# A change to a kernel

A Trainium2 kernel in raw Bass. Each change is traced through the code before it is run; then its result is given, and at the end why.

## The inputs

The reference program's inputs, by name, type and shape:

~~~text
L0_attn_x: float32 [4, 512, 128]
L0_attn_w_qkv: float32 [384, 128]
L0_attn_b_qkv: float32 [384]
L0_attn_w_out: float32 [128, 128]
L0_attn_b_out: float32 [128]
L0_ffn_Wg: float32 [128, 8]
L0_ffn_W1: float32 [8, 128, 256]
L0_ffn_b1: float32 [8, 256]
L0_ffn_W2: float32 [8, 256, 128]
L0_ffn_b2: float32 [8, 128]
L0_c: float32 [4, 128]
L0_wmod: float32 [128, 768]
L1_attn_Wq: float32 [128, 128]
L1_attn_Wk: float32 [128, 128]
L1_attn_Wv: float32 [128, 128]
L1_attn_Wo: float32 [128, 128]
L1_attn_bo: float32 [128]
L1_attn_betas: float32 [1, 4, 1, 1]
L1_attn_mem: float32 [4, 32, 32]
L1_attn_z: float32 [4, 32, 1]
L1_ffn_Wqkv: float32 [6, 128, 3072]
L1_ffn_q_scale: float32 [6, 64]
L1_ffn_k_scale: float32 [6, 64]
L1_ffn_Wo: float32 [6, 1024, 128]
L1_ffn_ln_g: float32 [6, 128]
L1_ffn_ln_b: float32 [6, 128]
L1_ffn_W1: float32 [6, 128, 682]
L1_ffn_b1: float32 [6, 682]
L1_ffn_W2: float32 [6, 341, 128]
L1_ffn_b2: float32 [6, 128]
L1_c: float32 [4, 128]
L1_wmod: float32 [128, 768]
~~~

## The kernel

This version passes the check below. Parts that the changes do not touch are left out, as marked.

~~~python
import math
from contextlib import ExitStack
import numpy as np
import concourse.bass as bass
from concourse import mybir
F32 = mybir.dt.float32
F32R = mybir.dt.float32r
BF16 = mybir.dt.bfloat16
ALU = mybir.AluOpType
ACT = mybir.ActivationFunctionType
AX = mybir.AxisListType
P = 128
# ... lines 13 to 20 left out
DEPTH, HL, DL, WIN = 6, 16, 64, 32
INNER = HL * DL
PAIRS = HL // 2
# ... lines 24 to 27 left out
G = P // GW
# ... lines 29 to 31 left out
def shape_constants():
# ... lines 33 to 39 left out
    i = (p % WIN)[:, None]
    j = np.arange(2 * WIN)[None, :]
    ok = (i <= j) & (j <= i + WIN)
    first = ok & ~((p[:, None] < WIN) & (j < WIN))
    wmask = np.stack([np.where(ok, 0.0, BIG), np.where(first, 0.0, BIG)], 1).astype(f)
    half = np.arange(0, DL, 2, dtype=f)
    inv_freq = f(1.0) / f(10000.0) ** (half / f(DL))
# ... lines 47 to 49 left out
    base = (half + f(0.4 * DL)) / f(1.4 * DL)
    power = (t - S // 2) / f(WIN // 2)
    sc = base[None, :] ** power[:, None]
    sc = np.concatenate([sc, sc], -1)
    sign = np.where(np.arange(DL) < DL // 2, -1.0, 1.0).astype(f)
# ... lines 55 to 57 left out
    rot = rot.reshape(4, T, P, DL).transpose(2, 0, 1, 3).astype(f)
    rev = np.broadcast_to(np.arange(NE, 0, -1, dtype=f), (P, T, NE))
# ... lines 60 to 63 left out
class Chain:
    def __init__(self, eng, sem, base=0):
        self.eng, self.sem, self.base, self.n = eng, sem, base, 0
    def do(self, ins):
        self.mark(ins)
        self.settle()
    def mark(self, ins):
        ins.then_inc(self.sem, 1)
# ... lines 72 to 80 left out
def build(nc, ins, out):
    ctx = ExitStack()
    with ctx:
        def sb(name, shape, dt=F32):
            return ctx.enter_context(nc.sbuf_tensor(name, shape, dt))
        def here():
            return (nc.sbuf_base + 31) // 32 * 32
        def sem(name):
            return ctx.enter_context(nc.semaphore(name))
# ... lines 90 to 94 left out
        wmask = sb("wmask", [P, 2, 2 * WIN])
        rot = sb("rot", [P, 4, T, DL])
# ... lines 97 to 122 left out
        wo = sb("wo", [P, PAIRS, P])
# ... lines 124 to 126 left out
        qks = sb("qks", [P, 2, DEPTH + 1, DL])
        lcol = sb("lcol", [P, DEPTH, 9])
        rtab = sb("rtab", [P, 4, T, DL])
# ... lines 130 to 183 left out
        setup.at = pt_at
# ... lines 185 to 215 left out
        ss = a.take(2, 2 * HL).rearrange("p k (h u) -> p k h u", u=2)
        rr = a.take(2, HL)
        rl = a.take(2, HL)
        rs = a.take(2, HL)
        Vt = a.take(T, INNER)
        qT = a.take(PAIRS, P)
        kT = a.take(PAIRS, WIN + S)
        Tm = a.take(HL, 2 * WIN)
        E0 = a.take(HL, 2 * WIN)
        mx = a.take(HL)
        sm = a.take(HL)
        ri = a.take(HL)
        PT = a.take(PAIRS, P)
# ... lines 229 to 231 left out
        V2 = slab[:, 0:G * INNER].rearrange("p (b w f) -> p b w f", b=2, w=G)
        Ex = (E0, slab[:, G * INNER:(G + 1) * INNER].rearrange("p (h k) -> p h k", k=2 * WIN))
# ... lines 234 to 238 left out
        oo = ctx.enter_context(nc.psum_tensor("oo", [P, 2, S], F32))
# ... lines 240 to 242 left out
        AUX = oo[:, 1]
# ... lines 244 to 247 left out
        ld_q, ld_k, ld_v, ld_wo, ld_ff = sem("ld_q"), sem("ld_k"), sem("ld_v"), sem("ld_wo"), sem("ld_ff")
# ... lines 249 to 280 left out
        qk_tr, qk_cp, sc_mm, t_sub, e_exp, ri_ok = (
            sem("qk_tr"), sem("qk_cp"), sem("sc_mm"), sem("t_sub"), sem("e_exp"), sem("ri_ok"))
        e_tr, en_ok = sem("e_tr"), sem("en_ok")
# ... lines 284 to 299 left out
        NORM_AT = {n_: i for i, n_ in enumerate(NORMS)}
        ENTERED = {n_: i for i, n_ in enumerate(n_ for n_ in NORMS if n_[0] != "A")}
        NORM_BANKS = {n_: (sc[:, 1], oo[:, 1]) for n_ in NORMS}
        for b_ in range(B):
            NORM_BANKS["A", b_] = (None, AUX)
            NORM_BANKS["D", b_] = (oo[:, 0], oo[:, 1])
# ... lines 306 to 308 left out
        NORM_BANKS["C", 3] = (oo[:, 0], oo[:, 1])
        LN_COLS = {"A": (CA, SA), "B": (CB, SB), "C": (6 + CA, 6 + SA), "D": (6 + CB, 6 + SB)}
        FFB = (oo, tr, oo)
        WOB = (sc[:, 0], oo[:, 1])
        LD_W = (ld_q, ld_k, ld_v)
        LNB_BANKS = (oo[:, 0], tr[:, 0])
# ... lines 315 to 319 left out
        NB = DEPTH * B
        NTILE = NB * T
# ... lines 322 to 336 left out
        TX, TA, TZ, MY, MZ = NTILE - 3, NTILE - 2, NTILE - 1, NB - 2, NB - 1
        LAST_FF = {MY: (pj, tr, pj), MZ: (pj, sc, oo)}
# ... lines 339 to 341 left out
        def _(sp):
            def load(dst, src, late=0):
                sp.dma_start(dst, src, allow_slow_non_contiguous=True).then_inc((ld_const, ld_mid, ld_late)[late], 16)
                N_CONST.append(late)
            x_v = ins["L0_attn_x"].rearrange("b (t p) k -> b p t k", p=P)
            def load_x(b):
                sp.dma_start(rows(b), x_v[b]).then_inc(ld_x[b], 16)
            load(ident[:, :], ins["ident"])
            load_x(0)
            for k in range(2):
                load(cT[:, k, :], ins[f"L{k}_c"].rearrange("b k -> k b"))
            for k in range(2):
                load(wmod[:, k, :], ins[f"L{k}_wmod"])
            load(wnat[:, 0:3, :], ins["L0_attn_w_qkv"].rearrange("(a n) k -> n a k", a=3))
            for k, n in enumerate(("L0_attn_w_out", "L1_attn_Wq", "L1_attn_Wk", "L1_attn_Wv", "L1_attn_Wo")):
                load(wnat[:, 3 + k, :], ins[n])
            load(beta[:, 0, :], ins["L1_attn_betas"].rearrange("a h b c -> (a h b c)").partition_broadcast(P))
            sp.wait_ge(zeroed, 1)
            for j in range(2):
                for c in range(3):
                    load(bst[c * GW:(c + 1) * GW, 0, j, :],
                         ins["L0_attn_b_qkv"][j * P:(j + 1) * P].rearrange("(g r) -> r g", g=G), 1)
            load(bv[:, :], ins["L0_attn_b_qkv"][2 * P:3 * P].partition_broadcast(P), 1)
            load(bout[:, 0:1], ins["L0_attn_b_out"].unsqueeze(1), 1)
            load(bout[:, 1:2], ins["L1_attn_bo"].unsqueeze(1), 1)
            load(hm[:, :], ins["hm"], 1)
            load(alibi, ins["alibi"], 1)
            for b in range(1, B):
                load_x(b)
            load(wg[:, :], ins["L0_ffn_Wg"], 2)
            load(mw1, ins["L0_ffn_W1"].rearrange("e k h -> k e h"), 2)
            load(mw2, ins["L0_ffn_W2"].rearrange("e (c k) n -> k e c n", c=2), 2)
            for c in range(2):
                load(mb1[:, :, c], ins["L0_ffn_b1"][:, c * P:(c + 1) * P].rearrange("e k -> k e"), 2)
            load(mb2[:, :], ins["L0_ffn_b2"], 2)
            load(rev[:, :, :], ins["rev"], 2)
            load(causal, ins["causal"], 2)
            sp.wait_ge(zeroed, 3)
            for h in range(H1):
                load(memz[h * D1:(h + 1) * D1, h * D1:(h + 1) * D1], ins["L1_attn_mem"][h], 2)
                load(memz[h * D1:(h + 1) * D1, P + h:P + h + 1], ins["L1_attn_z"][h], 2)
            load(wmask[:, :, :], ins["wmask"], 2)
            load(rot[:, :, :, :], ins["rot"], 2)
            load(qks[:, 0, 0:DEPTH, :], ins["L1_ffn_q_scale"].partition_broadcast(P), 2)
            load(qks[:, 1, 0:DEPTH, :], ins["L1_ffn_k_scale"].partition_broadcast(P), 2)
            for k, n in enumerate(("L1_ffn_ln_g", "L1_ffn_ln_b", "L1_ffn_b2")):
                load(lcol[:, :, k], ins[n].rearrange("l k -> k l"), 2)
            for k, (o, n) in enumerate(CH):
# ... lines 390 to 396 stand in the diff
                             ins["L1_ffn_Wqkv"][l:l + 1, :, k * INNER:(k + 1) * INNER]
# ... lines 398 to 405 stand in the diff
                             ).then_inc(ld_ff, 16)
                for k, (o, n) in enumerate(CH):
                    sp.dma_start(w2[0:n, k, :],
                                 ins["L1_ffn_W2"][l:l + 1, o:o + n, :].rearrange("a k n -> (a k) n")
                                 ).then_inc(ld_ff, 16)
            def windows(g, t):
                sp.wait_ge(v_cp, g * 2 + 2)
                wait(sp, o_mm, g - 1)
                for u in range(2):
                    f = slice(u * S, (u + 1) * S)
                    for w in range(1, G):
                        sp.dma_start(V2[u * DL:(u + 1) * DL, t % 2, w, :],
                                     Vt[(w - 1) * WIN:(w + 1) * WIN, t, f]).then_inc(v2_in[t % 2], 16)
                    sp.dma_start(V2[u * DL + WIN:(u + 1) * DL, t % 2, 0, :], Vt[0:WIN, t, f]
                                 ).then_inc(v2_in[t % 2], 16)
                    if t > 0:
                        sp.dma_start(V2[u * DL:u * DL + WIN, t % 2, 0, :], Vt[P - WIN:P, t - 1, f]
                                     ).then_inc(v2_in[t % 2], 16)
            def slot(s_):
                l, b, t, g = s_.l, s_.b, s_.t, s_.g
# ... lines 426 to 438 left out
            def gate_spread(b):
                sp.wait_ge(s_ev, b + 1)
                sp.dma_start(gate_mem[b], sT[0:NE, :]).then_inc(gate_out, 16)
                if b == 0:
                    sp.wait_ge(pv_done, B * H0 // 4)
                if b >= 2:
                    sp.wait_ge(m_sc, (b - 1) * NE)
                sp.wait_ge(gate_out, b * 16 + 16)
                for n in range(TURNED, NE):
                    sp.dma_start(gate_rows[:, b % 2, n - TURNED, :], gate_mem[b, n].partition_broadcast(P)
# ... lines 449 to 451 left out
            sp.wait_ge(scores, B * H0 * T + 3 * H1 * T)
            for k in range(3):
                sp.dma_start(wqkv[:, k, :], ins["L1_ffn_Wqkv"][0, :, k * INNER:(k + 1) * INNER]
                             ).then_inc(LD_W[k], 16)
            sp.wait_ge(pv_done, B // 2 * 10)
            wo_weights(0)
            ff_weights(0)
            sp.wait_ge(zeroed, 8)
            run_slots(slot)
            windows(TZ, T - 1)
            out_v = out.rearrange("b (t p) k -> b p t k", p=P)
            for b in range(B):
                sp.wait_ge(f_cp, b + 1)
                sp.dma_start(out_v[b], fout[:, b, :].rearrange("p (t k) -> p t k", k=P)).then_inc(st_out, 16)
            sp.wait_ge(st_out, 16 * B)
# ... lines 467 to 472 left out
        def _(pe):
            def mm(o, l, r, start=True, stop=True, **k):
                return nc.tensor.matmul(o, l, r, start=start, stop=stop, **k)
# ... lines 476 to 504 left out
            for k in range(2):
                for j in range(6):
                    last = mm(pj[:, 0, (6 * k + j) * B:(6 * k + j + 1) * B],
# ... lines 508 to 511 left out
            def stack(k, b, i, bank):
                mm(bank, wst[:, k, i % 2, i // 2, :], H(b)).then_inc(st_mm, 1)
            def value_rows(k, b, bank):
                for t in range(T):
                    last = mm(bank[:, t * P:(t + 1) * P], H(b)[:, t * P:(t + 1) * P], wT[:, 4 * k + 2, :])
# ... lines 517 to 525 left out
            def mem_query(b, bank):
                mm(bank, wT[:, 4, :], H(b)).then_inc(qk_mm, 1)
            def memory(b, banks):
                pe.wait_ge(elu_s, b + 1)
                for t in range(T):
                    last = mm(banks[t // 2][:, (t % 2) * (P + H1):(t % 2 + 1) * (P + H1)],
# ... lines 532 to 541 left out
            def out_project(k, b, bank):
                pe.wait_ge(of_ev, k * B + b + 1)
                mm(bank, wT[:, 4 * k + 3, :], OS[b % 2]).then_inc(prj, 1)
            def group_out(k, g):
                gb = places(k)[3]
                pe.wait_ge(o_copied, gb + g + 1)
                for t in range(T):
                    last = tp(oo[:, 0, t * P:(t + 1) * P], OTs[:, t * P:(t + 1) * P])
# ... lines 550 to 560 left out
            def weigh(k, g, i, lo, hi):
                nh = places(k)[0]
                for j in range(lo, hi):
                    for r in range(4):
                        h, q = 4 * g + r, slice(32 * r, 32 * r + 32)
                        last = mm(oo[q, 0, i * P:(i + 1) * P], VH[(h // nh + k) % 2][:, j, h % nh, :],
                                  PTh[:, h % PTR, BLK[i] + j, :], start=(j == 0), stop=(j == i),
                                  skip_group_check=True)
                if j == T - 1:
                    last.then_inc(pv_done, 1)
            def heads(k, h0, h1, each):
                nh, hb, sbs, gb = places(k)
                for h in range(h0, h1 + 2):
# ... lines 574 to 579 left out
                    for i in range(T):
                        if h < h1:
# ... lines 582 to 586 left out
                            mm(SBANK[n % 3][:, 0:(i + 1) * P], q_[:, i * P:(i + 1) * P],
# ... lines 588 to 612 left out
            def first_layer(h):
# ... lines 614 to 616 left out
                if b < B - 1:
# ... lines 618 to 629 left out
                    for f, i in enumerate(FILL.get(r, ())):
# ... lines 631 to 634 left out
                        stack(0, b + 1, i, oo[:, 0] if f else AUX)
                    if r == 12:
                        pe.wait_ge(o_tok, h // 4 - 1)
                        value_rows(0, b + 1, oo[:, 0])
# ... lines 639 to 656 left out
            def logits(b, bank):
                for t in range(T):
                    last = mm(bank[:, t * NE:(t + 1) * NE], H(b)[:, t * P:(t + 1) * P], wg[:, :])
                last.then_inc(lg_mm, 1)
            def up(j):
                b, n = divmod(j, NE)
                for c in range(2):
                    if j >= 1:
                        pe.wait_ge(m_relu, j * 2 - 1 + c)
                    mm(pj[:, c], mw1[:, n, c * P:(c + 1) * P], H(b)).then_inc(m_h, 1)
            def spread(j):
# ... lines 668 to 672 left out
                for t in range(T):
                    w = GATES[b % 2][:, t * NE + n:t * NE + n + 1].broadcast_to([P, P])
                    last = tp(tr[:, j % 2, t * P:(t + 1) * P], w)
                last.then_inc(m_bc, 1)
            def down(j):
                b, n = divmod(j, NE)
                if n == 0:
# ... lines 680 to 684 left out
                    mm(oo[:, 0], mb2[:, :], sT[0:NE, :], stop=False)
                pe.wait_ge(m_sc, j + 1)
                for c in range(2):
                    last = mm(oo[:, 0], mw2[:, n, c, :], hsc[:, j % 2, c, :], start=False,
                              stop=(n == NE - 1 and c == 1))
                last.then_inc(m_y, 1)
            def beside(b, n):
# ... lines 692 to 707 left out
                if b >= 2:
# ... lines 709 to 711 left out
                    if n == 3:
                        memory(b - 2, (sc[:, 1], oo[:, 1]))
# ... lines 714 to 745 left out
            def second_layer():
# ... lines 747 to 769 left out
                out_turn(1, 1, oo[:, 0])
# ... lines 771 to 774 left out
                out_project(1, 1, oo[:, 0])
# ... lines 776 to 799 left out
                for u in range(2):
                    mm(sc[:, u], ident[:, :], YT[:, 0:S])
# ... lines 802 to 824 left out
            def project(g, t, c):
# ... lines 826 to 829 left out
                x_, w_ = slice(t * P, (t + 1) * P), slice(c % 2 * S, (c % 2 + 1) * S)
                k = c // 2
                mm(pj[:, c % 2], xs_hi[:, x_], w_hi[k][:, w_], stop=False)
                mm(pj[:, c % 2], xs_hi[:, x_], w_lo[:, k, w_], start=False, stop=False)
                mm(pj[:, c % 2], xs_lo[:, x_], w_hi[k][:, w_], start=False).then_inc(pj_mm, 1)
            def turn(g, t, j):
                pe.wait_ge(qk_rdy, g * 2 + j // 2 + 1)
                for u in range(4):
                    pr = 4 * (j % 2) + u
                    last = tp(tr[:, j % 2, u * P:(u + 1) * P], ra[:, t % 2, j // 2, pr * P:(pr + 1) * P])
                last.then_inc(qk_tr, 1)
            def turn_probs(g, j):
                pe.wait_ge(en_ok, g + 1)
                for u in range(4):
                    pr = 4 * j + u
                    last = tp(tr[:, j, u * P:(u + 1) * P], Ex[g % 2][:, 2 * pr:2 * pr + 2, :])
                last.then_inc(e_tr, 1)
            def window_scores(g, t, i):
                pe.wait_ge(qk_cp, g * 4 + 3 + i)
                if i == 0:
                    pe.wait_ge(masked, g + 1)
                for pr in range(4 * i, 4 * i + 4):
                    for u in range(2):
                        d = slice(u * DL, (u + 1) * DL)
                        for w in range(G):
                            last = mm(sc[w * WIN:(w + 1) * WIN, u, pr * 2 * WIN:(pr + 1) * 2 * WIN],
                                      qT[d, pr, w * WIN:(w + 1) * WIN],
                                      kT[d, pr, t * P + w * WIN:t * P + (w + 2) * WIN],
                                      start=False, stop=True, skip_group_check=True)
                if i == 1:
                    last.then_inc(sc_mm, 1)
            def values(g, i):
                n, t = divmod(g, T)
                if i == 0:
                    pe.wait_ge(pt_cp, g * 2 + 2)
# ... lines 865 to 878 stand in the diff
                o, w = CH[k]
                mm(bank[0:w, 0], w1[:, DI + o:DI + o + w], hB)
                mm(bank[0:w, 1], w1[:, o:o + w], hB).then_inc(w1_mm, 1)
            def slot(s_):
                l, b, t, n, g = s_.l, s_.b, s_.t, s_.n, s_.g
                m1, m2 = s_.m1, s_.m2
                def turn_q():
                    for j in range(2):
                        if g >= 2:
                            pe.wait_ge(qk_cp, (g - 2) * 4 + 3 + j)
                        if t == 1 and m2 is not None and j == 0:
                            pe.wait_ge(lnb_out, m2 + 1)
                        if t == 2 and m2 is not None:
                            pe.wait_ge(ff_ev, m2 * FFC + 2)
                        turn(g - 1, t - 1, j)
                def turn_k():
                    for j in range(2):
                        if g >= 3:
                            pe.wait_ge(pt_cp, (g - 3) * 2 + j + 1)
                        else:
# ... lines 899 to 915 left out
                def wo_half(m, i):
                    pe.wait_ge(o_cp, (m * T + 2 + 2 * i) * 2)
                    half = slice(i * (S // 2), (i + 1) * (S // 2))
                    for p_ in range(PAIRS):
                        last = mm(WOB[i][:, half], wo[:, p_, :], oT[:, p_, half], start=(p_ == 0),
                                  stop=(p_ == PAIRS - 1))
                    if i == 0:
                        last = mm(sc[:, 0, S // 2:S], w_hi[0][:, 0:P], xs_hi[:, 0:S // 2], start=False,
                                  skip_group_check=True)
                    last.then_inc(wo_mm, 1)
                def ff_down(m):
                    pe.wait_ge(ff_ev, m * FFC + 3)
                    for k, (o, w) in enumerate(CH):
                        last = mm(oo[:, 0], w2[0:w, k, :], fa[0:w, k, :], start=(k == 0), stop=(k == FFC - 1))
                    last.then_inc(w2_mm, 1)
                if b == 0 and t == 0:
                    pe.wait_ge(wl_ok[0], l + 1)
                if t < 2:
                    pe.wait_ge(xs_l, n * 2 + t + 1)
                project(g, t, 0)
                project(g, t, 1)
                if g > 0:
                    crossing(g, 1)
                if t == 1 and m2 is not None:
                    pe.wait_ge(o_cp, (g - 3) * 2)
                    pe.wait_ge(lnb_out, m2 + 1)
                    if b == 2:
                        pe.wait_ge(ld_ff, l * 64 + 64)
                    ff_up(m2, 0, FFB[0])
                if t == 3 and m1 is not None:
                    wo_half(m1, 1)
                if g >= 1:
# ... lines 948 to 954 stand in the diff
                    pe.wait_ge(o_cp, (g - 3) * 2)
                    ff_down(m2)
                if b == 0 and t == 0:
                    pe.wait_ge(wl_ok[1], l + 1)
                project(g, t, 2)
                if g == 0:
                    crossing(g, 1)
                if g >= 3:
                    probs()
                project(g, t, 3)
                crossing(g, 2)
                if g >= 3:
                    banks_free()
                    values(g - 3, 0)
                if g >= 1:
                    turn_k()
                if g >= 3:
                    values(g - 3, 1)
                if t == 0 and m2 is not None:
                    pe.wait_ge(qk_cp, (g - 1) * 4 + 3)
# ... lines 975 to 1001 left out
            def last_out_project(i):
                half = slice(i * (S // 2), (i + 1) * (S // 2))
                for p_ in range(PAIRS):
                    last = mm(WOB[i][:, half], wo[:, p_, :], oT[:, p_, half], start=(p_ == 0),
                              stop=(p_ == PAIRS - 1))
                last.then_inc(wo_mm, 1)
            def last_down(m):
                for k, (o, w) in enumerate(CH):
                    pe.wait_ge(ff_ev, m * FFC + max(k, 1) + 1)
                    last = mm(LAST_DOWN[m], w2[0:w, k, :], fa[0:w, k, :], start=(k == 0), stop=(k == FFC - 1))
                last.then_inc(w2_mm, 1)
            def drain():
                for j in range(2):
                    pe.wait_ge(qk_cp, (TZ - 1) * 4 + 3 + j)
                    turn(TZ, T - 1, j)
                for j in range(2):
                    pe.wait_ge(qk_cp, TZ * 4 + j + 1)
# ... lines 1019 to 1021 left out
                for j in range(2):
                    pe.wait_ge(pt_cp, TX * 2 + j + 1)
                    turn(TZ, T - 1, 2 + j)
                values(TX, 1)
                pe.wait_ge(qk_cp, TZ * 4 + 3)
                norm_back(LNB, LNB_BANKS[1], MY)
                window_scores(TZ, T - 1, 0)
                window_scores(TZ, T - 1, 1)
                pe.wait_ge(lnb_out, MY + 1)
                for j in range(2):
                    turn_probs(TA, j)
                pe.wait_ge(v_cp, TZ * 2 + 2)
                ff_up(MY, 0, LAST_FF[MY][0])
                values(TA, 0)
                values(TA, 1)
                pe.wait_ge(t_sub, TZ + 1)
                pe.wait_ge(o_cp, TA * 2)
                last_out_project(0)
                final(0)
                for j in range(2):
                    pe.wait_ge(pt_cp, TA * 2 + j + 1)
                    turn_probs(TZ, j)
                values(TZ, 0)
                values(TZ, 1)
# ... lines 1046 to 1054 left out
                norm_in(LNB, oo[:, 0], xsF)
# ... lines 1056 to 1066 left out
        def _(ve):
# ... lines 1068 to 1078 left out
            def ln_apply(sems, bank, k):
                ve.wait_ge(sems[2], k + 1)
                for t in range(T):
                    last = v.tensor_scalar(xn[:, t, :], bank[:, t * P:(t + 1) * P], mv[:, t, 0:1],
                                           rstd[:, t:t + 1], ALU.subtract, ALU.mult)
# ... lines 1084 to 1104 left out
            v.tensor_tensor(cw[:, 2], cw[:, 0], cT[:, :, :], ALU.mult).then_inc(silu_d, 1)
            ch.do(v.tensor_scalar(beta[:, 2, :], beta[:, 1, :], 1.0, None, ALU.add))
            ch.do(v.reciprocal(beta[:, 1, :], beta[:, 2, :]))
            ch.do(v.tensor_scalar(beta[:, 2, :], beta[:, 1, :], -1.0, 1.0, ALU.mult, ALU.add))
# ... lines 1109 to 1113 left out
            for k in range(2):
                for j in range(2):
                    for c in range(3):
                        v.tensor_scalar(wst[:, k, j, :, c * GW:(c + 1) * GW],
                                        wT[:, 4 * k + j, :].rearrange("p (g r) -> p g r", r=GW),
                                        1 / math.sqrt(D0) if k == 0 and j == 0 else 1.0, None, ALU.mult)
# ... lines 1120 to 1123 left out
            ch.do(v.tensor_scalar(bst[:, 0, 0, :], bst[:, 0, 0, :], 1 / math.sqrt(D0), None, ALU.mult))
# ... lines 1125 to 1130 left out
            for j in (GA, GB, 6 + GA, 6 + GB):
                ins_ = v.tensor_scalar(gsgn[:, :, j], modT[:, :, j], 0.0, 2.0, ALU.is_ge, ALU.mult)
            ch.do(ins_)
            for j in (GA, GB, 6 + GA, 6 + GB):
                ins_ = v.tensor_scalar(gneg[:, :, j], modT[:, :, j], -1.0, 0.25, ALU.mult, ALU.max)
# ... lines 1136 to 1139 left out
            for j in (GA, GB, 6 + GA, 6 + GB):
                ins_ = v.scalar_tensor_tensor(out=modT[:, :, j], in0=gsgn[:, :, j], scalar=-1.0,
                                              in1=modT[:, :, j], op0=ALU.add, op1=ALU.mult)
            ch.do(ins_)
            ve.sem_inc(mod_ok, 1)
            def low(k, b, i, bank):
                g_, j = i // 2, i % 2
                q = slice((j + 1) * GW, (j + 2) * GW)
# ... lines 1148 to 1173 left out
            def memory(b, banks):
# ... lines 1175 to 1180 left out
                ch.do(v.tensor_tensor(den, den, beta[:, 1, :].unsqueeze(1).broadcast_to([P, T, H1]),
                                      ALU.mult))
                for t in range(T):
                    z = (t % 2) * (P + H1)
                    ins_ = v.tensor_tensor(
                        AM(b)[:, t, :].rearrange("p (h d) -> p h d", d=D1),
                        banks[t // 2][:, z:z + P].rearrange("p (h d) -> p h d", d=D1),
                        den[:, t, :].unsqueeze(2).broadcast_to([P, H1, D1]), ALU.mult)
                ins_.then_inc(am_ok, 1)
            def mix(b):
# ... lines 1191 to 1193 left out
                for t in range(T):
                    ins_ = v.tensor_tensor(o[:, t], o[:, t],
                                           beta[:, 2, :].unsqueeze(2).broadcast_to([P, H1, D1]), ALU.mult)
                ch.do(ins_)
                v.tensor_tensor(o_, o_, AM(b), ALU.add).then_inc(mixed, 1)
            def add_out(k, b, bank):
                ve.wait_ge(prj, k * B + b + 1)
                g_ = 6 * k + GA
                ch.do(v.tensor_scalar(tmp[:, :], bank, bout[:, k:k + 1], modT[:, b, g_:g_ + 1],
                                      ALU.add, ALU.mult))
                v.tensor_tensor(X(b), X(b), tmp[:, :], ALU.add).then_inc(x_add, 1)
            def group_out(k, g):
# ... lines 1206 to 1208 left out
                s_ = slice(4 * g % (2 * H0), 4 * g % (2 * H0) + 4)
                ve.wait_ge(o_tr, gb + g + 1)
                o = OT(k, b).rearrange("p t (h d) -> p t h d", d=d)[:, :, gl:gl + 4, :]
                i_ = oo[:, 0].rearrange("p (t h d) -> p t h d", t=T, d=PADH)
# ... lines 1213 to 1216 left out
                for t in range(T):
                    last = v.tensor_tensor(o[:, t], i_[:, t, :, 0:d], rinv[:, s_, t].unsqueeze(2)
                                           .broadcast_to([P, 4, d]), ALU.mult)
# ... lines 1220 to 1256 left out
            def first_layer(h):
# ... lines 1258 to 1260 left out
                if b < B - 1:
# ... lines 1262 to 1264 left out
                    for f, i in enumerate(FILL.get(r, ())):
                        low(0, b + 1, i, oo[:, 0] if f else AUX)
                    if r == 12:
                        value_rows(0, b + 1, oo[:, 0])
# ... lines 1269 to 1284 left out
            def wide(k):
                return rs4[:, k].unsqueeze(2).broadcast_to([P, T, NE])
# ... lines 1287 to 1291 left out
            def route_sum(b):
# ... lines 1293 to 1295 left out
                ch.do(v.tensor_tensor(R[2], R[1], wide(2), ALU.mult))
            def pick(src, m, eq, key, first, s):
                ch.do(v.tensor_reduce(rs4[:, m], R[src], AX.X, ALU.max))
                ch.do(v.tensor_tensor(R[eq], R[src], wide(m), ALU.is_equal))
                ch.do(v.tensor_tensor(R[key], R[eq], rev[:, :, :], ALU.mult))
                ch.do(v.tensor_reduce(rs4[:, s], R[key], AX.X, ALU.max))
                ch.do(v.tensor_tensor(R[first], rev[:, :, :], wide(s), ALU.is_equal))
            def route_pick(b, n):
                if n == 0:
                    pick(2, 3, 3, 4, 5, 0)
                else:
                    ch.do(v.scalar_tensor_tensor(out=R[6], in0=R[5], scalar=-2.0, in1=R[2], op0=ALU.mult,
                                                 op1=ALU.add))
                    pick(6, 4, 7, 8, 9, 1)
            def route_out(b):
# ... lines 1311 to 1313 left out
                ch.do(v.tensor_tensor(R[10], R[10], R[2], ALU.mult))
                v.tensor_tensor(R[11 + b % 2], R[10], wide(5), ALU.mult).then_inc(routed, 1)
            def add_experts(b):
                ve.wait_ge(m_y, (b + 1) * NE)
                ch.do(v.tensor_scalar(tmp[:, :], oo[:, 0], modT[:, b, GB:GB + 1], None, ALU.mult))
                v.tensor_tensor(X(b), X(b), tmp[:, :], ALU.add).then_inc(x_add, 1)
            def experts():
                for j in range(NE * B):
# ... lines 1322 to 1337 left out
                    v.tensor_tensor(hsc[:, j % 2], hes[:, j % 2], gate.unsqueeze(1).broadcast_to([P, 2, S]),
                                    ALU.mult).then_inc(m_sc, 1)
# ... lines 1340 to 1345 left out
                    if b >= 2:
# ... lines 1347 to 1350 left out
                        if n == 3:
                            memory(b - 2, (sc[:, 1], oo[:, 1]))
# ... lines 1353 to 1369 left out
            def second_layer():
# ... lines 1371 to 1389 left out
                add_out(1, 1, oo[:, 0])
# ... lines 1391 to 1423 left out
            def table_rows(l, dst):
                for k in range(2):
                    qv = qks[:, k, l:l + 1, :]
                    v.tensor_tensor(dst[:, 2 * k], rot[:, 2 * k], qv.broadcast_to([P, T, DL]), ALU.mult)
                    for u in range(2):
                        h_ = slice(u * DL // 2, (u + 1) * DL // 2)
                        o_ = slice((1 - u) * DL // 2, (2 - u) * DL // 2)
                        last = v.tensor_tensor(dst[:, 2 * k + 1, :, h_], rot[:, 2 * k + 1, :, h_],
                                               qks[:, k, l:l + 1, o_].broadcast_to([P, T, DL // 2]),
                                               ALU.mult)
# ... lines 1434 to 1441 left out
            def rotate(g, t, c):
# ... lines 1443 to 1445 left out
                src = pj[:, c % 2].rearrange("p (h u d) -> p h u d", u=2, d=DL // 2)
                tc_ = rtab[:, 2 * k, t, :].rearrange("p (u d) -> p u d", u=2)
                ts_ = rtab[:, 2 * k + 1, t, :].rearrange("p (u d) -> p u d", u=2)
                wide = [P, PAIRS, 2, DL // 2]
                co = slice(hf * S, (hf + 1) * S)
                v.tensor_tensor(ra[:, t % 2, k, co].rearrange("p (h u d) -> p h u d", u=2, d=DL // 2), src,
                                tc_.unsqueeze(1).broadcast_to(wide), ALU.mult)
                v.tensor_tensor(rb[:, k, co].rearrange("p (h u d) -> p h u d", u=2, d=DL // 2),
                                src[:, :, ::-1, :], ts_.unsqueeze(1).broadcast_to(wide), ALU.mult
                                ).then_inc(rot_ev, 1)
            def lengths(g, c):
                k, hf = c // 2, c % 2
                v.tensor_reduce(ss[:, k, hf * PAIRS:(hf + 1) * PAIRS, 0],
                                sq[:, c % 2].rearrange("p (h d) -> p h d", d=DL), AX.X, ALU.add
                                ).then_inc(ss_ok, 1)
            def clamp(g, k):
                ve.wait_ge(ss_ok, g * 4 + 2 * k + 2)
                wait(ve, qk_rdy, g * 2 - 2 + k + 1)
                v.tensor_reduce(rr[:, k, :], ss[:, k, :, :], AX.X, ALU.max).then_inc(r_ok, 1)
            def soft1(g):
                ve.wait_ge(sc_mm, g + 1)
                s_v = sc[:, :, :].rearrange("p u (a b) -> p (u a) b", b=2 * WIN)
                v.tensor_reduce(mx, s_v, AX.X, ALU.max).then_inc(mx_ok, 1)
                ve.wait_ge(mx_ok, g + 1)
                v.tensor_tensor(Tm.rearrange("p (a u) b -> p u a b", u=2),
                                sc[:, :, :].rearrange("p u (a b) -> p u a b", b=2 * WIN),
                                mx.rearrange("p (u a) -> p u a", u=2).unsqueeze(3)
                                .broadcast_to([P, 2, PAIRS, 2 * WIN]), ALU.subtract).then_inc(t_sub, 1)
            def sums(g):
                ve.wait_ge(e_exp, g + 1)
                wait(ve, en_ok, g)
# ... lines 1477 to 1482 stand in the diff
            def tables(l):
                wait(ve, tab_ok, l * 2)
                table_rows(l, rnext).then_inc(tabs, 1)
            def ff_gate(m, k, bank):
                w = CH[k][1]
                ve.wait_ge(gelu_ev, m * FFC + k + 1)
                v.scalar_tensor_tensor(out=fa[0:w, k, :], in0=bank[0:w, 1], scalar=lcol[0:w, m // B, 3 + k:4 + k],
                                       in1=ge[0:w, k, :], op0=ALU.add, op1=ALU.mult).then_inc(ff_ev, 1)
            def add_attention(m, i):
                at = m % B * S + i * (S // 2)
                half = YT[:, at:at + S // 2]
                ve.wait_ge(wo_mm, m * 2 + i + 1)
                v.tensor_tensor(half, WOB[i][:, i * (S // 2):(i + 1) * (S // 2)], half, ALU.add
                                ).then_inc(y_att, 1)
            def add_ff(m, bank):
                y = YT[:, m % B * S:m % B * S + S]
                ve.wait_ge(w2_mm, m + 1)
                v.scalar_tensor_tensor(out=y, in0=bank, scalar=lcol[:, m // B, 2:3], in1=y,
                                       op0=ALU.add, op1=ALU.add).then_inc(y_ff, 1)
            def slot(s_):
# ... lines 1503 to 1516 left out
                if g == 0:
                    crossing(g, 2)
                lengths(g, 1)
                if g > 0:
                    crossing(g, 2)
                if t == 1 and m1 is not None:
                    add_attention(m1, 0)
                if t == 2 and m2 is not None:
                    add_ff(m2, oo[:, 0])
                if t == 3 and m1 is not None:
                    add_attention(m1, 1)
                if g >= 2:
                    sums(g - 2)
                if b == 0 and t == 0:
                    ve.wait_ge(tab_ok, l * 2 + 2)
                wait(ve, qk_tr, (g - 2) * 4 + 4)
                rotate(g, t, 2)
                if g == 0:
                    ve.wait_ge(zeroed, 10)
                clamp(g, 0)
# ... lines 1537 to 1542 stand in the diff
                    tables(l + 1)
                lengths(g, 3)
                clamp(g, 1)
                crossing(g, 4)
                if t == 1 and m2 is not None:
                    ff_gate(m2, 1, FFB[1])
                    ff_gate(m2, 2, FFB[2])
                if t == 3 and m1 is not None:
                    ln_stats(LNB, LNB_BANKS[0], m1, m1)
                if g >= 1:
                    soft1(g - 1)
            ve.sem_inc(y_ff, 1)
            def final_sum(b):
                if b == 0:
                    ve.wait_ge(sum_ok, NTILE * 2)
                ve.wait_ge(y_ff, (DEPTH - 1) * B + b + 2)
                v.scalar_tensor_tensor(out=fin[:, b, :], in0=YT[:, b * S:(b + 1) * S],
                                       scalar=modT[:, b, 6 + GB:7 + GB], in1=XT[:, b * S:(b + 1) * S],
                                       op0=ALU.mult, op1=ALU.add).then_inc(x_fin, 1)
            def final_copy(b):
                ve.wait_ge(f_tr, b + 1)
                v.tensor_copy(fout[:, b, :], LAST_TURN[b]).then_inc(f_cp, 1)
            def drain():
# ... lines 1566 to 1575 stand in the diff
                add_attention(MZ, 1)
                ff_gate(MY, 2, LAST_FF[MY][2])
                final_copy(1)
                add_ff(MY, LAST_DOWN[MY])
                ln_stats(LNB, oo[:, 0], MZ, MZ)
                ln_apply(LNB, oo[:, 0], MZ)
                final_sum(2)
                for k in range(FFC):
                    ff_gate(MZ, k, LAST_FF[MZ][k])
                final_copy(2)
                add_ff(MZ, LAST_DOWN[MZ])
                final_sum(3)
                final_copy(3)
            run_slots(slot)
            drain()
        @block.scalar
        def _(ac):
            def act(o, i, f, **k):
                return nc.scalar.activation(o, i, f, **k)
            def log_exp_tables():
                nc.scalar.add_instruction(mybir.InstLoadActFuncSet(
                    name=nc.get_next_instruction_name(), act_func_set_id=LOG_EXP, ins=[], outs=[]))
# ... lines 1598 to 1626 left out
            def group_out(k, g):
# ... lines 1628 to 1631 left out
                act(OTs, oo[:, 0], ACT.Copy).then_inc(o_copied, 1)
# ... lines 1633 to 1658 left out
            def first_layer(h):
# ... lines 1660 to 1662 left out
                if b < B - 1:
                    if r == 2:
                        norm_end("A", b + 1)
                    for f, i in enumerate(FILL.get(r, ())):
                        high(0, b + 1, i, oo[:, 0] if f else AUX)
# ... lines 1668 to 1702 left out
            def second_layer():
# ... lines 1704 to 1713 left out
                out_copy(1, 1, oo[:, 0])
# ... lines 1715 to 1743 left out
            def shifted(dst, y, lo, hi):
                act(dst[0:hp, lo:hi], y[0:hp, lo:hi], ACT.Copy)
                a_ = max(lo, 1)
                return act(dst[hp:P, a_:hi], y[hp:P, a_ - 1:hi - 1], ACT.Copy)
# ... lines 1748 to 1765 left out
            def copy_v(g, t, c):
                ac.wait_ge(pj_mm, g * 6 + c + 5)
                act(Vt[:, t, :].rearrange("p (u a d) -> p a u d", u=2, d=DL)[:, 4 * c:4 * c + 4],
                    pj[:, c].rearrange("p (a u d) -> p a u d", u=2, d=DL), ACT.Copy).then_inc(v_cp, 1)
# ... lines 1770 to 1774 left out
            def take_qk_part(g, t, j):
                ac.wait_ge(qk_tr, g * 4 + j + 1)
                src = tr[:, j % 2].rearrange("p (a b) -> p a b", b=P)
                pr = slice(4 * (j % 2), 4 * (j % 2) + 4)
                dst = qT[:, pr, :] if j < 2 else kT[:, pr, WIN + t * P:WIN + (t + 1) * P]
                act(dst, src, ACT.Copy).then_inc(qk_cp, 1)
            def mask(g, t):
                wait(ac, t_sub, g)
                act(sc[:, :, :].rearrange("p u (a b) -> p (u a) b", b=2 * WIN),
                    wmask[:, 1 if t == 0 else 0, :].unsqueeze(1).broadcast_to([P, HL, 2 * WIN]), ACT.Copy
                    ).then_inc(masked, 1)
            def take_probs(g, j):
# ... lines 1787 to 1789 left out
                act(PT[:, 4 * j:4 * j + 4, :], tr[:, j].rearrange("p (a b) -> p a b", b=P), ACT.Copy
                    ).then_inc(pt_cp, 1)
            def take_out(g, j):
# ... lines 1793 to 1799 left out
                act(oT[:, 4 * j:4 * j + 4, t * P:(t + 1) * P], oo[:, j].rearrange("p (a b) -> p a b", b=P),
# ... lines 1801 to 1805 left out
            def weigh_scores(g):
                ac.wait_ge(t_sub, g + 1)
                wait(ac, e_tr, (g - 1) * 2)
                act(Ex[g % 2], Tm, ACT.Exp, scale=8.0).then_inc(e_exp, 1)
# ... lines 1810 to 1883 left out
            def drain():
                for j in range(2):
                    take_qk_part(TZ, T - 1, j)
                weigh_scores(TA)
                for j in range(2):
                    take_probs(TX, j)
                mask(TZ, T - 1)
                for j in range(2):
                    take_qk_part(TZ, T - 1, 2 + j)
# ... lines 1893 to 1895 left out
                for j in range(2):
                    take_probs(TA, j)
                weigh_scores(TZ)
                gelu(MY, 0, LAST_FF[MY][0])
                take_out(TA, 0)
                take_out(TA, 1)
                for j in range(2):
                    take_probs(TZ, j)
                gelu(MY, 1, LAST_FF[MY][1])
                take_out(TZ, 0)
                take_out(TZ, 1)
# ... lines 1907 to 1915 left out
        def _(gp):
            p_ = nc.gpsimd
            ch = Chain(gp, pool_c)
            p_.memset(bst[:, :, :, :], 0.0).then_inc(zeroed, 1)
            p_.memset(memz[:, :], 0.0).then_inc(zeroed, 1)
            p_.memset(lcol[:, :, :], 0.0).then_inc(zeroed, 1)
            ch.do(p_.memset(half_neg[:, :], -0.5))
            def power(sems, k):
                gp.wait_ge(sems[7], k + 1)
                p_.tensor_scalar(rstd[:, :], mv[:, :, 1], 1.0, EPS, ALU.mult, ALU.add).then_inc(sems[1], 1)
                gp.wait_ge(sems[1], k + 1)
                p_.tensor_tensor(rstd[:, :], rstd[:, :], half_neg[:, 0:T], ALU.pow).then_inc(sems[2], 1)
            def mask_heads():
                for h in range(B * H0):
# ... lines 1930 to 1935 left out
                    gp.wait_ge(st_lo, made(0, b) + 2 * g_ + 1)
                    if h >= 2:
                        gp.wait_ge(scores, (h - 1) * T)
                    p_.tensor_scalar(Qm[:, h % 2, :], QS[b % 2][:, g_, :], hm[:, hl % (H0 // G):hl % (H0 // G) + 1],
                                     1.0, ALU.mult, ALU.mult).then_inc(q_masked, 1)
            power(LNA, 0)
            gp.wait_ge(ld_mid, n_mid)
            mask_heads()
            for area in (xs_hi[:, 0:1].bitcast(F32), xs_lo[:, 0:1].bitcast(F32), xsF[:, 0:1],
                         qks[:, :, DEPTH, :]):
                p_.memset(area, 0.0).then_inc(zeroed, 1)
            for i in range(NORM_AT["B", B - 1], len(NORMS) - 2):
                power(LNA, i)
            gp.wait_ge(scores, B * (H0 + H1) * T)
            p_.memset(V2, 0.0).then_inc(zeroed, 1)
            def add_parts(g, t, k):
                gp.wait_ge(rot_ev, g * 4 + 2 * k + 2)
                r_ = ra[:, t % 2, k, :]
                p_.tensor_tensor(r_, r_, rb[:, k, :], ALU.add).then_inc(sum_ok, 1)
            def newton(g, k):
                gp.wait_ge(pow_ok, g * 2 + k + 1)
                p_.tensor_tensor(rl[:, k, :], rs[:, k, :], rs[:, k, :], ALU.mult).then_inc(newt, 1)
                gp.wait_ge(newt, g * 8 + 4 * k + 1)
                p_.tensor_tensor(rl[:, k, :], rl[:, k, :], rr[:, k, :], ALU.mult).then_inc(newt, 1)
                gp.wait_ge(newt, g * 8 + 4 * k + 2)
                p_.tensor_scalar(rl[:, k, :], rl[:, k, :], -0.5, 1.5, ALU.mult, ALU.add).then_inc(newt, 1)
                gp.wait_ge(newt, g * 8 + 4 * k + 3)
                p_.tensor_tensor(rs[:, k, :], rs[:, k, :], rl[:, k, :], ALU.mult).then_inc(newt, 1)
            def scaled(g, t, k):
                gp.wait_ge(sum_ok, g * 2 + k + 1)
                gp.wait_ge(newt, g * 8 + 4 * k + 4)
                r3 = ra[:, t % 2, k, :].rearrange("p (h d) -> p h d", d=DL)
                p_.tensor_tensor(r3, r3, rs[:, k, :].unsqueeze(2).broadcast_to([P, HL, DL]), ALU.mult
                                 ).then_inc(qk_rdy, 1)
            def low_half(k, y, lo, hi):
                gp.wait_ge(xs_h, k)
                hp = P // 2
                p_.tensor_tensor(xs_lo[0:hp, lo:hi], y[0:hp, lo:hi], xs_hi[0:hp, lo:hi], ALU.subtract
                                 ).then_inc(xs_m, 1)
                gp.wait_ge(xs_m, k)
                a_ = max(lo, 1)
                p_.tensor_tensor(xs_lo[hp:P, a_:hi], y[hp:P, a_ - 1:hi - 1], xs_hi[hp:P, a_:hi], ALU.subtract
                                 ).then_inc(xs_l, 1)
                gp.wait_ge(xs_l, k)
# ... lines 1980 to 1990 stand in the diff
                if s_.ahead is not None and b == B - 1 and t == T - 1:
# ... lines 1992 to 1999 stand in the diff
                newton(g, 0)
                if t == 0:
                    low_half(n * 2 + 2, YT[:, s_.y0:s_.y0 + S], P, S)
                scaled(g, t, 0)
                if s_.ahead is not None and t == 2:
                    low_half(n * 2 + 3, YT[:, s_.ahead:s_.ahead + S], 0, P)
                newton(g, 1)
                if t == 3 and s_.m1 is not None:
                    power(LNB, s_.m1)
                scaled(g, t, 1)
            weights_low(0, 0)
            gp.wait_ge(wl_ok[0], 1)
            low_half(1, YT[:, 0:S], 0, P)
            gp.wait_ge(pv_done, B // 2 * 10)
# ... lines 2014 to 2021 stand in the diff
        'L1_attn_Wv', 'L1_attn_Wo', 'L1_attn_bo', 'L1_attn_betas', 'L1_attn_mem', 'L1_attn_z',
        'L1_ffn_Wqkv', 'L1_ffn_q_scale', 'L1_ffn_k_scale', 'L1_ffn_Wo', 'L1_ffn_ln_g', 'L1_ffn_ln_b',
        'L1_ffn_W1', 'L1_ffn_b1', 'L1_ffn_W2', 'L1_ffn_b2', 'L1_c', 'L1_wmod']
def kernel(**inputs):
    import concourse.bacc as _bacc
    from concourse.bass_utils import run_bass_kernel_spmd as _run
    nc = _bacc.Bacc("TRN2", target_bir_lowering=False, num_devices=1)
    arrays, aps = {}, {}
    for name, a in [(n, inputs[n]) for n in _INS] + list(shape_constants().items()):
        a = np.ascontiguousarray(a)
        arrays[f"in_{name}"] = a
        aps[name] = nc.dram_tensor(f"in_{name}", a.shape, mybir.dt.from_np(a.dtype), kind="ExternalInput").ap()
    out = nc.dram_tensor("out_x", (B, S, P), F32, kind="ExternalOutput").ap()
    build(nc, aps, out)
    r = _run(nc, [arrays], core_ids=[0])
    return r.results[0]["out_x"]
~~~

## The check

Each version is built for the chip and then run in the instruction-level simulator with its race detector on. The run must end, and the outputs must be finite and agree with the reference within bounds. A version can fail by a data race, a semaphore race, a deadlock, NaN or inf, wrong values, a read of memory that it has not written, or a refusal by the build. The simulator fills memory that was never written with NaN and refuses most reads of bytes that still belong to an earlier tile.

## Change 1, to the kernel above

~~~diff
--- before.py
+++ after.py
@@ -390,7 +390,7 @@
                 for part_ in range(2):
                     load(lcol[0:n, :, 3 + 3 * part_ + k],
                          ins["L1_ffn_b1"][:, part_ * DI + o:part_ * DI + o + n].rearrange("l k -> k l"), 2)
-            w_v = ins["L1_ffn_Wo"].rearrange("l (p k) n -> l k p n", k=P)
+            w_v = ins["L1_ffn_Wo"].rearrange("l (a o k) n -> l o k a n", o=4, k=DL)
             def qkv_weights(l, k):
                 wait(sp, pj_mm, (l * (T * B) - 1) * 6 + 2 + 2 * k)
                 sp.dma_start(wqkv[:, k, :],
@@ -398,8 +398,8 @@
                              .rearrange("a k n -> (a k) n")).then_inc(LD_W[k], 16)
             def wo_weights(l):
                 wait(sp, wo_mm, l * (2 * B))
-                sp.dma_start(wo[:, :, :], w_v[l:l + 1].rearrange("a k p n -> (a k) p n")
-                             ).then_inc(ld_wo, 16)
+                for o, (u, c) in enumerate(((0, 0), (1, 1), (0, 1), (1, 0))):
+                    sp.dma_start(wo[c * DL:(c + 1) * DL, 4 * u:4 * u + 4, :], w_v[l, o]).then_inc(ld_wo, 16)
             def ff_weights(l):
                 wait(sp, w2_mm, l * B)
                 sp.dma_start(w1[:, :], ins["L1_ffn_W1"][l:l + 1].rearrange("a k n -> (a k) n")
@@ -865,14 +865,15 @@
                     pe.wait_ge(v2_in[t % 2], (n * 20 + 10 * (t // 2) + 10) * 16 if t % 2 else
                                (n * 18 + 10 * (t // 2) + 8) * 16)
                     wait(pe, o_cp, g * 2)
-                for a_ in range(4):
+                for a_ in (2 * i, 2 * i + 1):
                     for w in range(G):
                         q = slice(w * WIN, (w + 1) * WIN)
-                        for u in range(2):
-                            d, k = slice(u * DL, (u + 1) * DL), (u + i) % 2
-                            pr = 4 * k + a_
-                            last = mm(oo[d, k, a_ * P + w * WIN:a_ * P + (w + 1) * WIN],
-                                      V2[d, t % 2, w, pr * DL:(pr + 1) * DL], PT[d, pr, q], skip_group_check=True)
+                        for pr in (2 * a_, 2 * a_ + 1):
+                            for u in range(2):
+                                d, c = slice(u * DL, (u + 1) * DL), (u + pr) % 2
+                                last = mm(oo[c * DL:(c + 1) * DL, u, a_ * P + w * WIN:a_ * P + (w + 1) * WIN],
+                                          V2[d, t % 2, w, pr * DL:(pr + 1) * DL], PT[d, pr, q],
+                                          skip_group_check=True)
                 if i == 1:
                     last.then_inc(o_mm, 1)
             def ff_up(m, k, bank):
@@ -948,7 +949,7 @@
                     turn_q()
                 if t == 1 and m1 is not None:
                     if b == 1:
-                        pe.wait_ge(ld_wo, l * 16 + 16)
+                        pe.wait_ge(ld_wo, l * 64 + 64)
                     pe.wait_ge(t_sub, g - 1)
                     wo_half(m1, 0)
                 if t == 2 and m2 is not None:
@@ -1477,6 +1478,10 @@
                 v.tensor_reduce(sm, Ex[g % 2], AX.X, ALU.add).then_inc(sm_ok, 1)
                 ve.wait_ge(sm_ok, g + 1)
                 v.reciprocal(ri, sm).then_inc(ri_ok, 1)
+            def normalise(g):
+                ve.wait_ge(ri_ok, g + 1)
+                v.tensor_tensor(Ex[g % 2], Ex[g % 2], ri.unsqueeze(2).broadcast_to([P, HL, 2 * WIN]), ALU.mult
+                                ).then_inc(en_ok, 1)
             def weights_low(l, k):
                 ve.wait_ge(wh_ok[k], l + 1)
                 v.tensor_tensor(w_lo[:, k, :], wqkv[:, k, :], w_hi[k][:, :], ALU.subtract).then_inc(wl_ok[k], 1)
@@ -1537,6 +1542,8 @@
                 if b == 0 and t == 0:
                     weights_low(l, 2)
                 rotate(g, t, 3)
+                if g >= 2:
+                    normalise(g - 2)
                 lengths(g, 2)
                 crossing(g, 3)
                 if b == B - 1 and t == 0 and l < DEPTH - 1:
@@ -1566,10 +1573,12 @@
                 final_sum(0)
                 ln_apply(LNB, LNB_BANKS[0], MY)
                 sums(TA)
+                normalise(TA)
                 final_sum(1)
                 soft1(TZ)
                 final_copy(0)
                 sums(TZ)
+                normalise(TZ)
                 ff_gate(MY, 0, LAST_FF[MY][0])
                 add_attention(MZ, 0)
                 ff_gate(MY, 1, LAST_FF[MY][1])
@@ -1980,11 +1989,6 @@
             def weights_low(l, k):
                 gp.wait_ge(wh_ok[k], l + 1)
                 p_.tensor_tensor(w_lo[:, k, :], wqkv[:, k, :], w_hi[k][:, :], ALU.subtract).then_inc(wl_ok[k], 1)
-            def normalise(g):
-                gp.wait_ge(ri_ok, g + 1)
-                e_ = Ex[g % 2]
-                p_.tensor_tensor(e_, e_, ri.unsqueeze(2).broadcast_to([P, HL, 2 * WIN]), ALU.mult
-                                 ).then_inc(en_ok, 1)
             def slot(s_):
                 l, b, t, n, g = s_.l, s_.b, s_.t, s_.n, s_.g
                 add_parts(g, t, 0)
@@ -1992,8 +1996,6 @@
                     weights_low(l + 1, 0)
                 if g == 1:
                     power(LNA, NORM_AT["D", 3])
-                if g >= 2:
-                    normalise(g - 2)
                 add_parts(g, t, 1)
                 if g == 0:
                     power(LNA, NORM_AT["D", 2])
@@ -2014,8 +2016,6 @@
             p_.memset(kT[:, :, 0:WIN], 0.0).then_inc(zeroed, 1)
             p_.memset(ss[:, :, :, 1], 1e-24).then_inc(zeroed, 1)
             run_slots(slot)
-            normalise(TA)
-            normalise(TZ)
             power(LNB, MZ)
 _INS = ['L0_attn_x', 'L0_attn_w_qkv', 'L0_attn_b_qkv', 'L0_attn_w_out', 'L0_attn_b_out', 'L0_ffn_Wg',
         'L0_ffn_W1', 'L0_ffn_b1', 'L0_ffn_W2', 'L0_ffn_b2', 'L0_c', 'L0_wmod', 'L1_attn_Wq', 'L1_attn_Wk',
~~~

### Trace

1. The hunks in order.
   - `w_v` is re-viewed as `"l (a o k) n -> l o k a n"` with o=4, k=64, so a=4.
   - `wo_weights` goes from one DMA to four, each into `wo[c*DL:(c+1)*DL, 4*u:4*u+4, :]`, each adding 16 to `ld_wo`.
   - `values` has new loops: `a_` in (2i, 2i+1), then w, pr, u. It writes PSUM `oo` bank u, half c = (u+pr)%2.
   - The PE wait on `ld_wo` changes from l*16+16 to l*64+64.
   - `normalise` is defined on the Vector engine (touches `Ex`, `ri`, `ri_ok`, `en_ok`).
   - It is called after `rotate(g, t, 3)` and twice in the Vector drain.
   - The Pool definition, its slot call and its two drain calls go.

2. Weight view. INNER = 16*64 = 1024 = 4*4*64, so a row index is (4a+o)*64+k, and o selects heads o, 4+o, 8+o, 12+o. `w_v[l, o]` has shape [64, 4, 128]. The destination `wo[c*64:c*64+64, 4u:4u+4, :]` is also [64, 4, 128]. The innermost 128 floats are contiguous in DRAM, and the later dims of the SBUF side stay inside a partition. The four (u, c) pairs cover both halves of both column groups once, so all of `wo` is written.

3. Do the new places of `values` agree with `wo`? A head is 2*pr+u, since Q, K and V put u in the partition half or the `u*S` column block and pr in the pair. With pr = 2a_+r, c = (u+r)%2, so r = (u+c)%2 and the head is 4a_+2r+u.
   - u=0, c=0: r=0, o=0. First entry of the enumeration is (0,0).
   - u=1, c=1: r=0, o=1. Second entry is (1,1).
   - u=0, c=1: r=1, o=2. Third is (0,1).
   - u=1, c=0: r=1, o=3. Fourth is (1,0).
   
   `take_out` copies `oo[:, j]` to `oT[:, 4*j:4*j+4, ...]`, so bank u column block a_ becomes pair 4u+a_, matching `wo[:, 4u+a_]`. `wo_half` and `last_out_project` both contract `wo[:, p_, :]` with `oT[:, p_, half]` over all eight p_. The permutation is consistent for every a_.

4. Coverage of `oo` per tile. i=0 gives a_=0,1 and pr=0..3. i=1 gives a_=2,3 and pr=4..7. Each (a_, w, pr, u) writes 64 partitions by 32 columns at a_*128+w*32. The last is a_=3, w=3: columns 480 to 511, inside the 2 KiB bank. Both halves of both banks are filled once, and `o_mm` still fires on the last matmul of i==1. Matmuls complete in program order, so that increment covers all of them.

5. Could two row tiles collide in one bank? The row tile is d = u*64 and the bank is u, so row tile 0 writes only bank 0 and row tile 1 only bank 1. The Trainium skill (PSUM page) forbids different row tiles in the same bank at once; here they never share one. Both column tiles within a bank come from one row tile. `start=True` clears bits only, and no element is accumulated, so clearing a neighbour's bits loses nothing. Operands `V2[d]` and `PT[d, pr, q]` both begin at partition u*64; output begins at 0 or 64. These are legal tile positions.

6. Does values(.,0) now touch anything still live? Formerly i=0 wrote half 0 of bank 0 and half 1 of bank 1 over all columns; now it writes both halves in columns 0 to 255. The guard `wait(pe, o_cp, g * 2)` means both `take_out` copies of the prior tile ended, freeing whole banks. For other users, `banks_free()` precedes `values(g - 3, 0)` in the slot; its body is left out. The visible full-bank readers are `add_ff(m2, oo[:, 0])` and `add_attention` from `WOB[1]`, and each already overlapped bank 0 half 0 or bank 1 half 1. An `ff_up` output begins at row 0, so it also overlapped the old footprint in bank 0. A sufficient wait for those covers the new footprint. PT is guarded at i==0 by `pt_cp` g*2+2, which is all eight pairs.

7. `ld_wo` counts. Layer 0: four DMAs, total 64; PE waits 0*64+64 = 64. Layer 5: total 384; waits 384. Could a later layer's DMAs fill the count early? `wait(sp, wo_mm, l * (2 * B))` precedes all four. For l=1 it needs all eight projections of layer 0, and those follow PE's wait for 64. So every increment of one layer is in before the next starts, and the wait takes the full sum. The same wait protects the old `wo` from being overwritten while read.

8. `normalise` on the Vector engine, data. For g=0 (slot 2): `sums(0)` waits `e_exp` 1, reduces `Ex[0]`, waits `sm_ok` 1, runs reciprocal with `ri_ok`. `normalise(0)` waits `ri_ok` 1, then multiplies in place. The Trainium skill (VectorE page) says a same-engine read after write needs a semaphore; `ve.wait_ge(ri_ok, g + 1)` supplies it for `ri`, and `sm_ok` orders the reduce's read of `Ex` before the overwrite. Next slot, `sums(1)` has `wait(ve, en_ok, g)` = 1 before writing `sm` and `ri`. ACT rewrites `Ex[0]` in `weigh_scores(2)` after `e_tr` 2, hence after `turn_probs(0)`, which waited `en_ok` 1. Shapes: `Ex` [P,16,64], `ri` broadcast to [P,16,64], all SBUF fp32, same start quadrant.

9. Deadlock in the slots? Normalise calls run g-2 for slots 2..TZ, so tiles 0..TX, each once; the drain adds TA and TZ, keeping `en_ok` at the tile count. `values(g-3)` runs in PE slot g, so its probabilities need `normalise(g-3)`, issued in Vector slot g-1. The moved call waits only on `ri_ok`, earned earlier in the same slot. It adds no wait on another engine.

10. Deadlock in the drain? The Vector order is `sums(TA)`, `normalise(TA)`, `final_sum(1)`, `soft1(TZ)`, `final_copy(0)`, `sums(TZ)`, `normalise(TZ)`. PE runs `window_scores(TZ, ...)` before `turn_probs(TA)`, so `soft1(TZ)` is fed. PE's `turn_probs(TA)` needs `normalise(TA)`, which is before `soft1(TZ)`. PE's `final(0)` precedes `turn_probs(TZ)`, so `final_copy(0)` is not held by `normalise(TZ)`. ACT reaches `weigh_scores(TZ)` after `take_probs(TA)`, whose producer is already released. No cycle.

11. Did Pool's removed wait or increment order anything else? Pool loses `ri_ok`. Its remaining work has its own waits, `rot_ev`, `pow_ok`, `newt`, `sum_ok`, `xs_h` and `wh_ok` among them. In the other direction, `en_ok` once told Vector that Pool had passed `add_parts(g-1, t, 0)`. Could the `rb` overwrite have rested on that? `rotate(g,t,0)` and `(g,t,1)` run before `sums`, when only an older `en_ok` was seen, and for k=1 the old signal came before `add_parts(.., 1)`, so it never covered that read. The guard must be among rotate's left-out lines. `clamp` guards `rr` with `qk_rdy`, and `final_sum` waits `sum_ok` NTILE*2. PE reads `ra` under `qk_rdy`. Nothing printed leaned on the lost edge.

12. Weighing. The head permutation agrees in both places, counts match, and the engine move loses no edge that the printed code leaned on. The riskiest new access is the off-diagonal PSUM write `oo[c*DL:(c+1)*DL, u, ...]`, closed by bank index u tied to row tile u, with `wait(pe, o_cp, g * 2)` freeing whole banks. The residual risk lies in left-out waits, such as `banks_free` and rotate's. The forecast is a pass.

Verdict before the run: it passes the check (chance of passing: 90 in 100).

### Result

The version passed the check. It also gave the right result on a Trainium2 chip.

## Why change 1 passed

A near version failed with a data race:

~~~text
PsumBankConflict: PSUM bank conflict (core 0): PE WRITE(oo) and the earlier PE WRITE(oo) both use PSUM bank 7, partitions 0-31, and nothing orders them: the earlier instruction is PE instruction #2776 and engine PE is only synchronized with PE instructions through #2741. PSUM collision: two Tensor Engine matmuls from different row tiles (stationary operands at SBUF partitions 64 and 0, tiling mode 64x64) write the same PSUM bank quadrant (partitions 0-63 and 0-63) without ordering. The PE array runs different row tiles of one tiling mode concurrently; on trn2 this is NRT error 1004 (PSUM_COLLISION) at 4 or more fp32 columns per matmul and silently wrong sums at 1-2 columns.
[cut]
~~~

From that version to this one:

~~~diff
--- before.py
+++ after.py
@@ -391,5 +391,5 @@
                     load(lcol[0:n, :, 3 + 3 * part_ + k],
                          ins["L1_ffn_b1"][:, part_ * DI + o:part_ * DI + o + n].rearrange("l k -> k l"), 2)
-            w_v = ins["L1_ffn_Wo"].rearrange("l (p e u k) n -> l e u k p n", e=2, u=2, k=DL)
+            w_v = ins["L1_ffn_Wo"].rearrange("l (a o k) n -> l o k a n", o=4, k=DL)
             def qkv_weights(l, k):
                 wait(sp, pj_mm, (l * (T * B) - 1) * 6 + 2 + 2 * k)
@@ -399,8 +399,6 @@
             def wo_weights(l):
                 wait(sp, wo_mm, l * (2 * B))
-                for e in range(2):
-                    for u in range(2):
-                        c = (u + e) % 2
-                        sp.dma_start(wo[c * DL:(c + 1) * DL, e::2, :], w_v[l, e, u]).then_inc(ld_wo, 16)
+                for o, (u, c) in enumerate(((0, 0), (1, 1), (0, 1), (1, 0))):
+                    sp.dma_start(wo[c * DL:(c + 1) * DL, 4 * u:4 * u + 4, :], w_v[l, o]).then_inc(ld_wo, 16)
             def ff_weights(l):
                 wait(sp, w2_mm, l * B)
@@ -868,12 +866,11 @@
                                (n * 18 + 10 * (t // 2) + 8) * 16)
                     wait(pe, o_cp, g * 2)
-                for a0 in (0, 2):
+                for a_ in (2 * i, 2 * i + 1):
                     for w in range(G):
                         q = slice(w * WIN, (w + 1) * WIN)
-                        for a_ in (a0, a0 + 1):
+                        for pr in (2 * a_, 2 * a_ + 1):
                             for u in range(2):
-                                d, c, k = slice(u * DL, (u + 1) * DL), (u + a_) % 2, (u + i) % 2
-                                pr = 4 * k + a_
-                                last = mm(oo[c * DL:(c + 1) * DL, k, a_ * P + w * WIN:a_ * P + (w + 1) * WIN],
+                                d, c = slice(u * DL, (u + 1) * DL), (u + pr) % 2
+                                last = mm(oo[c * DL:(c + 1) * DL, u, a_ * P + w * WIN:a_ * P + (w + 1) * WIN],
                                           V2[d, t % 2, w, pr * DL:(pr + 1) * DL], PT[d, pr, q],
                                           skip_group_check=True)
~~~

Each version's `values` now lets a row tile write both partition halves of `oo`, so a bank shared by two row tiles would collide. The code prevents this by indexing the bank with the row tile: `d, c = slice(u * DL, (u + 1) * DL), (u + pr) % 2` and `oo[c * DL:(c + 1) * DL, u, ...]`. Operands at partition 0 always write bank 0 and operands at 64 always write bank 1, in both calls.

The near version took `c` from `(u + a_) % 2` and the bank from `k = (u + i) % 2`. The last matmul of `values(g, 0)` has a_=3, u=1: rows 64, bank 1, half 0. The first of `values(g, 1)` has a_=0, u=0: rows 0, bank 1, half 0. That fits the message's operands "64 and 0" and "partitions 0-63 and 0-63". The pair is likely this one; the message gives no call, and bank 0 swaps owner too.

The rule is in the message and in the Trainium skill's PSUM page: different row tiles of one tiling mode may not write one bank quadrant unordered, although matmuls complete in program order. The kernel before the change also swapped banks by `(u + i) % 2`, but its output half was `d`, so the row tiles stayed in different quadrants.

The trace in hindsight. The forecast was right. Step 5 decided it, by tying bank u to row tile u, and steps 3 and 7 closed the layout and the counts. One detail of step 6 was false: its list of full-bank readers. `add_attention` from `WOB[1]` reads only columns 256 to 511 of bank 1, and the list leaves out `ln_stats(LNB, LNB_BANKS[0], m1, m1)`, which is given all of `oo[:, 0]`; that reader also overlapped the old footprint in bank 0, so the forecast does not change. Recounted: o = 2r+u gives 0, 1, 2, 3 for the four (u, c) pairs; `ld_wo` reaches 64 after layer 0 and 384 after layer 5; `values` ends at column 511. Step 6 rested on the left-out body of `banks_free`, and its inference from old overlap to a sufficient wait is a guess for bank 1, since the widths in `CH` are not printed. Step 11 rested on rotate's left-out waits. The pass settles both for the simulator's race detector; the chip run shows only a right result.

To carry over. When a change lets a row tile of TensorE write other partition halves of PSUM, list (row tile, bank, quadrant) for every matmul, across successive calls as well as inside one loop, and check that no two row tiles of one tiling mode share a bank quadrant without ordering.
